# Router of the expert layer moved one step ahead: logits, sigmoid and top-2 pipelined across steps, with the exponential on GpSimd

A Trainium2 kernel in raw Bass, reviewed for correctness before it was run.

## The reference

~~~python
import numpy as np
import jax
import jax.numpy as jnp
def _softmax(x, axis=-1):
    return jax.nn.softmax(x, axis=axis)
def _gelu(x):
    return jax.nn.gelu(x, approximate=True)
def _silu(x):
    return jax.nn.silu(x)
def _sigmoid(x):
    return jax.nn.sigmoid(x)
def _layernorm(x, axis=-1, eps=1e-05):
    m = jnp.mean(x, axis=axis, keepdims=True)
    v = jnp.var(x, axis=axis, keepdims=True)
    return (x - m) / jnp.sqrt(v + eps)
def _scatter_add(tgt, idx, src, axis=0):
    return tgt.at[idx].add(src)
def _segment_sum(src, seg, n):
    return jax.ops.segment_sum(src, seg, n)
kernel_name = 'mk_adaln_d1_jaxref_r8_816e53'
def setup_inputs(seed: int=0):
    np.random.seed(seed)
    _w = jnp.asarray
    def _L0_attn_setup():
        import jax, jax.numpy as jnp
        import numpy as np
        D_MODEL, D_K, D_V, N_HEADS = (128, 64, 64, 16)
        B, T = (4, 256)
        def _xavier(key, shape, gain):
            fan_in, fan_out = (shape[0], shape[1])
            a = gain * np.sqrt(6.0 / (fan_in + fan_out))
            return jax.random.uniform(key, shape, jnp.float32, -a, a)
        key = jax.random.key(seed)
        ks = jax.random.split(key, 6)
        H, dk, dv, d = (N_HEADS, D_K, D_V, D_MODEL)
        return {'x': jax.random.normal(ks[0], (B, T, d), jnp.float32), 'W_q': _xavier(ks[1], (d, H * dk), 0.1), 'W_k': _xavier(ks[2], (d, H * dk), 0.1), 'W_v': _xavier(ks[3], (d, H * dv), 0.1), 'W_gate': _xavier(ks[4], (d, H * dk), 0.01), 'b_gate': jnp.full((H * dk,), 3.0, jnp.float32), 'W_o': _xavier(ks[5], (H * dv, d), 0.1)}
    _L0_attn_in = _L0_attn_setup()
    def _L0_ffn_setup():
        import jax, jax.numpy as jnp
        import numpy as np
        B, S, H = (2, 256, 128)
        E_ROUTED = 8
        TOP_K = 2
        I = 256
        key = jax.random.key(seed)
        ks = jax.random.split(key, 9)
        s = 0.02
        return {'x': jax.random.normal(ks[0], (B, S, H), dtype=jnp.float32), 'shared_gate': jax.random.normal(ks[1], (I, H), dtype=jnp.float32) * s, 'shared_up': jax.random.normal(ks[2], (I, H), dtype=jnp.float32) * s, 'shared_down': jax.random.normal(ks[3], (H, I), dtype=jnp.float32) * s, 'gate_w': jax.random.normal(ks[4], (E_ROUTED, H, I), dtype=jnp.float32) * s, 'up_w': jax.random.normal(ks[5], (E_ROUTED, H, I), dtype=jnp.float32) * s, 'down_w': jax.random.normal(ks[6], (E_ROUTED, I, H), dtype=jnp.float32) * s, 'router_w': jax.random.normal(ks[7], (E_ROUTED, H), dtype=jnp.float32) * s, 'routing_bias': jnp.zeros((E_ROUTED,), dtype=jnp.float32)}
    _L0_ffn_in = _L0_ffn_setup()
    _L0_c = _w((lambda *s: np.random.randn(*s).astype(np.float32) * 0.05)(32, 128))
    _L0_wmod = _w((lambda *s: np.random.randn(*s).astype(np.float32) * 0.05)(128, 6 * 128) * 128 ** (-0.5))
    _d = {'L0_attn_x': _L0_attn_in['x'], 'L0_attn_W_q': _L0_attn_in['W_q'], 'L0_attn_W_k': _L0_attn_in['W_k'], 'L0_attn_W_v': _L0_attn_in['W_v'], 'L0_attn_W_gate': _L0_attn_in['W_gate'], 'L0_attn_b_gate': _L0_attn_in['b_gate'], 'L0_attn_W_o': _L0_attn_in['W_o'], 'L0_ffn_shared_gate': _L0_ffn_in['shared_gate'], 'L0_ffn_shared_up': _L0_ffn_in['shared_up'], 'L0_ffn_shared_down': _L0_ffn_in['shared_down'], 'L0_ffn_gate_w': _L0_ffn_in['gate_w'], 'L0_ffn_up_w': _L0_ffn_in['up_w'], 'L0_ffn_down_w': _L0_ffn_in['down_w'], 'L0_ffn_router_w': _L0_ffn_in['router_w'], 'L0_ffn_routing_bias': _L0_ffn_in['routing_bias'], 'L0_c': _L0_c, 'L0_wmod': _L0_wmod}
    _x0 = _d['L0_attn_x']
    _d['L0_attn_x'] = jax.random.normal(jax.random.fold_in(jax.random.key(seed), 1), (32, 256, 128), dtype=_x0.dtype)
    del _x0
    return _d
def reference(L0_attn_x, L0_attn_W_q, L0_attn_W_k, L0_attn_W_v, L0_attn_W_gate, L0_attn_b_gate, L0_attn_W_o, L0_ffn_shared_gate, L0_ffn_shared_up, L0_ffn_shared_down, L0_ffn_gate_w, L0_ffn_up_w, L0_ffn_down_w, L0_ffn_router_w, L0_ffn_routing_bias, L0_c, L0_wmod):
    def _L0_attn_ref(x, W_q, W_k, W_v, W_gate, b_gate, W_o):
        import jax, jax.numpy as jnp
        import numpy as np
        D_MODEL, D_K, D_V, N_HEADS = (128, 64, 64, 16)
        B, T = (4, 256)
        def _xavier(key, shape, gain):
            fan_in, fan_out = (shape[0], shape[1])
            a = gain * np.sqrt(6.0 / (fan_in + fan_out))
            return jax.random.uniform(key, shape, jnp.float32, -a, a)
        Bn, Tn, d = x.shape
        H, dk, dv = (N_HEADS, D_K, D_V)
        q = (x @ W_q).reshape(Bn, Tn, H, dk)
        k = (x @ W_k).reshape(Bn, Tn, H, dk)
        v = (x @ W_v).reshape(Bn, Tn, H, dv)
        a = jax.nn.sigmoid(x @ W_gate + b_gate).reshape(Bn, Tn, H, dk)
        def step(S, qkva):
            q_t, k_t, v_t, a_t = qkva
            S = a_t[..., None] * S + k_t[..., None] * v_t[..., None, :]
            o_t = jnp.einsum('bhk,bhkv->bhv', q_t, S)
            return (S, o_t)
        S0 = jnp.zeros((Bn, H, dk, dv), x.dtype)
        qs = jnp.moveaxis(q, 1, 0)
        ks_ = jnp.moveaxis(k, 1, 0)
        vs = jnp.moveaxis(v, 1, 0)
        as_ = jnp.moveaxis(a, 1, 0)
        _, outs = jax.lax.scan(step, S0, (qs, ks_, vs, as_))
        out = jnp.moveaxis(outs, 0, 1).reshape(Bn, Tn, H * dv)
        return out @ W_o
    def _L0_ffn_ref(x, shared_gate, shared_up, shared_down, gate_w, up_w, down_w, router_w, routing_bias):
        import jax, jax.numpy as jnp
        import numpy as np
        B, S, H = (2, 256, 128)
        E_ROUTED = 8
        TOP_K = 2
        I = 256
        b, s, h = x.shape
        shared = jnp.einsum('bsi,hi->bsh', jax.nn.silu(jnp.einsum('bsh,ih->bsi', x, shared_gate)) * jnp.einsum('bsh,ih->bsi', x, shared_up), shared_down)
        logits = jnp.einsum('bsh,eh->bse', x, router_w) + routing_bias
        probs = jax.nn.sigmoid(logits)
        scores, indices = jax.lax.top_k(probs, TOP_K)
        scores = scores / jnp.sum(scores, axis=-1, keepdims=True)
        t = b * s
        xf = x.reshape(t, h)
        idx = indices.reshape(t, TOP_K)
        sc = scores.reshape(t, TOP_K)
        w = jnp.zeros((t, E_ROUTED), dtype=x.dtype)
        w = w.at[jnp.arange(t)[:, None], idx].add(sc)
        g = jax.nn.silu(jnp.einsum('th,ehi->tei', xf, gate_w))
        u = jnp.einsum('th,ehi->tei', xf, up_w)
        combined = jnp.einsum('tei,eih,te->th', g * u, down_w, w)
        return shared + combined.reshape(b, s, h)
    x = L0_attn_x
    mod = (_silu(L0_c) @ L0_wmod).reshape(L0_c.shape[0], 6, 1, -1)
    sa, ca, ga, sb, cb, gb = (mod[:, 0], mod[:, 1], mod[:, 2], mod[:, 3], mod[:, 4], mod[:, 5])
    ga = (2 * (ga >= 0) - 1) * jnp.maximum(jnp.abs(ga), 0.25)
    gb = (2 * (gb >= 0) - 1) * jnp.maximum(jnp.abs(gb), 0.25)
    h = _layernorm(x, axis=-1) * (1 + ca) + sa
    x = x + ga * _L0_attn_ref(h, L0_attn_W_q, L0_attn_W_k, L0_attn_W_v, L0_attn_W_gate, L0_attn_b_gate, L0_attn_W_o)
    h = _layernorm(x, axis=-1) * (1 + cb) + sb
    x = x + gb * _L0_ffn_ref(h, L0_ffn_shared_gate, L0_ffn_shared_up, L0_ffn_shared_down, L0_ffn_gate_w, L0_ffn_up_w, L0_ffn_down_w, L0_ffn_router_w, L0_ffn_routing_bias)
    return x
_drawn_inputs = setup_inputs
def setup_inputs(seed=0):
    import zlib
    import numpy as np
    out = dict(_drawn_inputs(seed))
    spreads = {'L0_attn_b_gate': (3.0, 0.6), 'L0_ffn_routing_bias': (0.0, 0.8)}
    factors = {'L0_attn_W_q': 8.0,
     'L0_attn_W_k': 8.0,
     'L0_attn_W_v': 8.0,
     'L0_attn_W_gate': 35.54,
     'L0_attn_W_o': 8.0,
     'L0_ffn_shared_gate': 8.0,
     'L0_ffn_shared_up': 8.0,
     'L0_ffn_shared_down': 8.0,
     'L0_ffn_gate_w': 8.0,
     'L0_ffn_up_w': 8.0,
     'L0_ffn_down_w': 8.0,
     'L0_ffn_router_w': 8.0,
     'L0_c': 8.0,
     'L0_wmod': 8.0}
    for name, (base, spread) in spreads.items():
        noise = np.random.default_rng([zlib.crc32(name.encode()), seed]).standard_normal(out[name].shape)
        drawn = base * np.exp(spread * noise) if base else spread * noise
        out[name] = jnp.asarray(drawn.astype(out[name].dtype))
    for name, factor in factors.items():
        out[name] = (out[name] * factor).astype(out[name].dtype)
    return out
~~~

## The kernel before

This version passed the check below.

Parts that the change does not touch are left out, as marked.

~~~python
import concourse.bass as bass
from concourse import mybir
from contextlib import ExitStack
B, T, D = 32, 256, 128
HEADS, DK = 16, 64
P = 128
PAIRS = HEADS * DK // P
CHUNKS = T // P
TILES = B * T // P
E, TOP = 8, 2
I = 256
IT = I // P
NE = E + 1
STEP = 512
ST = STEP // P
STEPS = B * T // STEP
EPS = 1e-5
GATE_FLOOR = 0.25
GROWTH_MAX = 1e30
GROWTH_CAP = 1e31
def block_kernel(nc, x, W_q, W_k, W_v, W_gate, b_gate, W_o, shared_gate, shared_up, shared_down,
                 gate_w, up_w, down_w, router_w, routing_bias, c, wmod, out):
    f32, f32r, i32, u32 = mybir.dt.float32, mybir.dt.float32r, mybir.dt.int32, mybir.dt.uint32
    ALU, ACT, AX = mybir.AluOpType, mybir.ActivationFunctionType, mybir.AxisListType
# ... lines 25 to 28 left out
    with ctx:
        def sb(name, shape, dt=f32):
            return ctx.enter_context(nc.sbuf_tensor(name, shape, dt))
        def sem(name):
            return ctx.enter_context(nc.semaphore(name))
        gate_rows_dram = nc.dram_tensor("gate_rows_dram", [B, 2, D], f32, kind="Internal").ap()
# ... lines 35 to 82 left out
        F = sb("F", [P, 2, T])
        G = sb("G", [P, 2, T])
        kt = sb("kt", [P, 2, T])
        qz = sb("qz", [P, 2, CHUNKS, 2, P])
        kx = sb("kx", [P, 2, P])
        A = sb("A", [P, 2, 2, 3, P])
        y_sb = sb("y_sb", [P, CHUNKS, D])
        grown = sb("grown", [P, 2])
        lg = sb("lg", [P, ST, E])
        lg_e = sb("lg_e", [P, ST, E])
        lg_1 = sb("lg_1", [P, ST, E])
        pr = sb("pr", [P, ST, E])
        top = sb("top", [P, ST, 8])
        top_i = sb("top_i", [P, ST, 8], u32)
        top_f = sb("top_f", [P, ST, TOP])
        tsum = sb("tsum", [P, ST])
        trec = sb("trec", [P, ST])
        score = sb("score", [P, ST, TOP])
        pick = sb("pick", [P, TOP, ST, E])
        wts = sb("wts", [P, ST, E])
        seq = lambda first, width: shared[:, first:first + width]
        wst = seq(0, 512).rearrange("p (m n) -> p m n", m=4)
        seq_qk, seq_a, seq_v = seq(512, 512), seq(1024, 256), seq(1280, 256)
        seq_kv, seq_S, seq_qS = seq(1536, 256), seq(1792, 256), seq(2048, 256)
        seq_o = seq(2304, 2048).rearrange("p (g t) -> p g t", g=PAIRS)
        spread, place = seq(4352, P), seq(4480, P)
        flag_p = sb("flag_p", [P, 1])
        ones = sb("ones", [P, 1])
        flag = sb("flag", [1, 1], i32)
        reverse = sb("reverse", [P, P])
        band = sb("band", [P, P + DK])
        banks = [ctx.enter_context(nc.psum_tensor(f"bank{n}", [P, 512], f32)) for n in range(8)]
        QK, Z, SD, SX, O, M = banks[0:2], banks[2], banks[3:5], banks[5], banks[6], banks[7]
        V = M
        GU, DN, M2, R = [banks[0:2], banks[2:4]], banks[4:6], banks[6], banks[7]
        s_c, s_wmod, s_rows, s_x, s_w, s_misc, s_gu_in = (sem(n) for n in (
            "c_loaded", "wmod_loaded", "rows_loaded", "x_loaded", "w_loaded", "misc_loaded", "gu_loaded"))
        s_ident, s_const = sem("ident_ready"), sem("consts_ready")
        s_ce, s_cs, s_cT_ps, s_cT = sem("c_exp"), sem("c_silu"), sem("cT_psum"), sem("cT_ready")
        s_mod_ps, s_mod = sem("mod_psum"), sem("mod_ready")
        s_grow_ps, s_grow, s_grow_out, s_gbc = sem("grow_psum"), sem("grow_ready"), sem("grow_stored"), sem("gates_loaded")
        s_rows_ps, s_rowsT = sem("rows_psum"), sem("rowsT_ready")
        s_sh_ps, s_sh = sem("shared_psum"), sem("shared_copied")
        s_wsplit, s_gusplit = sem("w_split"), sem("gu_split")
        s_veps = sem("variance_eps")
        s_st, s_hh, s_gm, s_rt, s_pk = (sem(n) for n in (
            "stats_ready", "h_high", "growth_seen", "routing_step", "pick_step"))
        s_dve = sem("vector_step")
        s_pool = sem("pool_step")
        s_mv, s_rs, s_xn, s_T, s_hf, s_hl = (sem(n) for n in (
            "moments_ready", "rstd_ready", "xn_ready", "xT_psum", "h_ready", "h_split"))
        s_z, s_qk, s_te, s_a, s_kt, s_qt, s_kx = (sem(n) for n in (
            "z_psum", "qk_psum", "tanh_exp", "gates_ready", "k_scaled", "q_scaled", "k_across"))
        s_sd, s_sx, s_am, s_ax, s_av, s_o = (sem(n) for n in (
            "diag_psum", "across_psum", "diag_masked", "across_copied", "o_psum", "o_copied"))
        s_vp, s_v, s_y, s_ys, s_xu = (sem(n) for n in (
            "v_psum", "v_copied", "y_psum", "y_copied", "x_updated"))
        s_fg, s_th, s_at = sem("products_scanned"), sem("tanh_ready"), sem("gate_ready")
# ... lines 141 to 157 left out
        def _(sp):
# ... lines 159 to 167 left out
            sp.dma_start(ga_all[:, 4:6, :].rearrange("p i h -> p (i h)"), shared_down).then_inc(s_misc, 16)
            sp.dma_start(rbias[:, :], routing_bias.rearrange("(a e) -> a e", a=1).broadcast_to([P, E])).then_inc(s_misc, 16)
            sp.dma_start(wo[:, :, :], W_o.rearrange("(g p) d -> p g d", p=P)).then_inc(s_misc, 16)
            sp.dma_start(xs[:, 2:TILES, :], x_tiles[:, 2:TILES, :]).then_inc(s_x, 16)
            sp.dma_start(down[:, 1:NE, :, :].rearrange("p e i d -> p (e i) d"),
                         down_w.rearrange("e (i p) d -> p (e i) d", p=P)).then_inc(s_misc, 16)
            sp.wait_ge(s_wsplit, 1)
            sp.dma_start(stage_gu[:, 1:NE, 0, :], gate_w.rearrange("e h i -> h e i")).then_inc(s_gu_in, 16)
            sp.dma_start(stage_gu[:, 1:NE, 1, :], up_w.rearrange("e h i -> h e i")).then_inc(s_gu_in, 16)
            sp.wait_ge(s_grow, 1)
            sp.dma_start(gate_rows_dram, grow[:, :, :]).then_inc(s_grow_out, 16)
            sp.wait_ge(s_grow_out, 16)
            sp.wait_ge(s_sh_ps, 3)
            for k, g in enumerate((ga_all, gb_all)):
                rows = gate_rows_dram[:, k, :].rearrange("(a b) d -> a b d", a=1)
                sp.dma_start(g[:, :, :], rows.broadcast_to([P, B, D])).then_inc(s_gbc, 16)
            with growing(sp):
                sp.wait_ge(s_xu, B + 1)
# ... lines 186 to 191 left out
        def _(pool):
            g = nc.gpsimd
            for credited in (s_sx, s_ys, s_am, s_ax, s_o, s_xu, s_fin, s_cb, s_add, s_fo):
                pool.sem_inc(credited, 1)
            g.memset(ident[:, :], 0.0).then_inc(s_pool, 1)
            g.memset(causal[:, :], 1.0).then_inc(s_pool, 1)
            pool.wait_ge(s_pool, 2)
            g.affine_select(out=ident[:, :], in_=ident[:, :], compare_op=ALU.not_equal, fill=1.0,
                            base=0, pattern=[[-1, P]], channel_multiplier=1).then_inc(s_ident, 1)
            g.affine_select(out=causal[:, :], in_=causal[:, :], compare_op=ALU.is_ge, fill=0.0,
                            base=0, pattern=[[1, P]], channel_multiplier=-1).then_inc(s_const, 1)
            g.iota(iota8[:, :], pattern=[[1, E]], base=0, channel_multiplier=0,
                   allow_small_or_imprecise_dtypes=True).then_inc(s_const, 1)
            g.memset(qz[:, :, :, :, :], 0.0).then_inc(s_const, 1)
            g.memset(A[:, :, :, :, :], 0.0).then_inc(s_const, 1)
            g.memset(neg_half[:, :], -0.5).then_inc(s_pool, 1)
            g.memset(ones[:, :], 1.0).then_inc(s_pool, 1)
            g.memset(cap[:, :], GROWTH_CAP).then_inc(s_const, 1)
            g.memset(grown[:, :], 0.0).then_inc(s_const, 1)
            pool.wait_ge(s_pool, 4)
            def alone(semaphore, count):
                count = count if isinstance(count, int) else pool.to_reg(count)
                pool.wait_ge(s_ident, 1)
                pool.wait_ge(semaphore, count)
            def inverse_std(moments, n_tiles, count, signal):
                alone(moments, count)
                g.tensor_scalar(veps[:, 0:n_tiles], mv[:, 0:n_tiles, 1], EPS, None, ALU.add).then_inc(s_veps, 1)
                pool.wait_ge(s_veps, count if moments is s_mv else count + B)
                g.tensor_tensor(rstd[:, 0:n_tiles], veps[:, 0:n_tiles], neg_half[:, 0:n_tiles], ALU.pow).then_inc(signal, 1)
            def gates(n, par):
                alone(s_th, n)
                g.tensor_scalar(ga_t[:, par, :], th[:, par, :], 0.5, 0.5, ALU.mult, ALU.add).then_inc(s_at, 1)
                alone(s_te, n)
                g.tensor_scalar(gi_t[:, par, :], ex[:, par, :], 1.0, 1.0, ALU.mult, ALU.add).then_inc(s_a, 1)
            def body(b, last):
                for p in range(PAIRS):
                    if not (last and p == PAIRS - 1):
                        gates(b * PAIRS + p + 2, (p + 1) % 2)
                    if p == 3 and not last:
                        inverse_std(s_mv, CHUNKS, b + 2, s_rs)
                pool.wait_ge(s_ys, b + 2)
                if last:
                    pool.wait_ge(s_gbc, 32)
                gate = ga_all[:, ds(b, 1), :].broadcast_to([P, CHUNKS, D])
                g.tensor_tensor(y_sb[:, :, :], y_sb[:, :, :], gate, ALU.mult).then_inc(s_pool, 1)
                pool.wait_ge(s_pool, b + 5)
                rows = xs[:, ds(b * CHUNKS, CHUNKS), :]
                g.tensor_tensor(rows, rows, y_sb[:, :, :], ALU.add).then_inc(s_xu, 1)
            inverse_std(s_mv, CHUNKS, 1, s_rs)
            gates(1, 0)
            pool.wait_ge(s_gbc, 32)
            with pool.Fori(0, B - 1) as b:
                body(b, False)
            body(B - 1, True)
            with growing(pool):
                g.memset(reverse[:, :], 0.0).then_inc(s_fc, 1)
                g.memset(band[:, :], 0.0).then_inc(s_fc, 1)
                pool.wait_ge(s_fc, 2)
                for h in range(2):
                    half = reverse[:, h * DK:(h + 1) * DK]
                    g.affine_select(out=half, in_=half, compare_op=ALU.not_equal, fill=1.0,
                                    base=-((h + 1) * DK - 1), pattern=[[1, DK]], channel_multiplier=1).then_inc(s_fc, 1)
                    column = (h + 1) * DK - 1
                    pool.wait_ge(s_fc, 2 * h + 3)
                    g.memset(band[h * DK:(h + 1) * DK, column:column + 1], 1.0).then_inc(s_fc, 1)
                    pool.wait_ge(s_fc, 2 * h + 4)
                with pool.Fori(0, B) as b:
                    alone(s_fmv, b + 1)
                    g.tensor_scalar(veps[:, 0:CHUNKS], mv[:, 0:CHUNKS, 1], EPS, None, ALU.add).then_inc(s_fve, 1)
                    pool.wait_ge(s_fve, b + 1)
                    g.tensor_tensor(rstd[:, 0:CHUNKS], veps[:, 0:CHUNKS], neg_half[:, 0:CHUNKS], ALU.pow).then_inc(s_frs, 1)
            inverse_std(s_mv2, ST, 1, s_rs2)
            def expert_step(j, last):
                for e in range(1, NE):
                    pool.wait_ge(s_cb, j * NE + e + 2)
                    if e > 1:
                        pool.wait_ge(s_add, j * E + e)
                    g.tensor_tensor(acc[:, :, :], acc[:, :, :], part[:, e % 2, :, :], ALU.add).then_inc(s_add, 1)
                    if e == 4 and not last:
                        inverse_std(s_mv2, ST, j + 2, s_rs2)
                pool.wait_ge(s_add, j * E + E + 1)
                gate = gb_all[:, ds(j * (STEP // T), STEP // T), :].rearrange("p (b a) d -> p b a d", a=1).broadcast_to([P, STEP // T, CHUNKS, D])
                a4 = acc[:, :, :].rearrange("p (b a) d -> p b a d", a=CHUNKS)
                g.tensor_tensor(a4, a4, gate, ALU.mult).then_inc(s_pool, 1)
                pool.wait_ge(s_pool, j + B + 5)
                rows = xs[:, ds(j * ST, ST), :]
                g.tensor_tensor(rows, rows, acc[:, :, :], ALU.add).then_inc(s_fin, 1)
            with pool.Fori(0, STEPS - 1) as j:
                expert_step(j, False)
            expert_step(STEPS - 1, True)
        @block.scalar
        def _(sc):
            a = nc.scalar
            sc.wait_ge(s_c, 16)
            a.activation(c_e[:, :], c_in[:, :], ACT.Exp, scale=-1.0).then_inc(s_ce, 1)
            sc.wait_ge(s_rowsT, 1)
            a.activation(half_bg[:, :], bgT[:, :], ACT.Copy, scale=0.5)
            a.activation(neg_bg[:, :], bgT[:, :], ACT.Copy, scale=-1.0).then_inc(s_const, 1)
            sc.wait_ge(s_const, 7)
            def modulate(shift, b):
                return mod[:, shift + 1, ds(b, 1)], mod[:, shift, ds(b, 1)]
            def tanh_exp(n, p, par):
                sc.wait_ge(s_z, n)
                a.activation(th[:, par, :], Z[:, 0:T], ACT.Tanh, scale=0.5, bias=half_bg[:, p:p + 1]).then_inc(s_th, 1)
                a.activation(ex[:, par, :], Z[:, 0:T], ACT.Exp, scale=-1.0, bias=neg_bg[:, p:p + 1]).then_inc(s_te, 1)
            def copy_v(n, half, chunk):
                sc.wait_ge(s_vp, n)
                a.activation(v_sb[:, chunk, half * 512:(half + 1) * 512], V[:, :], ACT.Copy).then_inc(s_v, 1)
            def h_attention(b, n):
                sc.wait_ge(s_T, n)
                scale, shift = modulate(0, b)
                a.activation(h_full[:, 0:T], M[:, 0:T], ACT.Identity, scale=scale, bias=shift).then_inc(s_hf, 1)
            def copy_o(n, p):
                sc.wait_ge(s_av, n)
                a.activation(oT[:, p, :], O[:, 0:T], ACT.Copy).then_inc(s_o, 1)
            def body(b, last):
                for p in range(PAIRS):
# ... lines 309 to 316 left out
                    if p == 7 and not last:
                        copy_v(b * 4 + 5, 0, 0)
                    sc.wait_ge(s_sx, n + 1)
                    a.activation(A[:, p % 2, :, 1, :], SX[:, 0:2 * P].rearrange("p (h t) -> p h t", h=2),
                                 ACT.Copy).then_inc(s_ax, 1)
# ... lines 322 to 325 left out
                copy_o(b * PAIRS + PAIRS, PAIRS - 1)
                sc.wait_ge(s_y, b + 1)
                sc.wait_ge(s_xu, b + 1)
                a.activation(y_sb[:, :, :], M[:, 0:CHUNKS * D].rearrange("p (c d) -> p c d", c=CHUNKS),
                             ACT.Copy).then_inc(s_ys, 1)
            sc.wait_ge(s_mod, 1)
            h_attention(0, 1)
            sc.wait_ge(s_sh, 1)
            sc.wait_ge(s_gusplit, 2)
            tanh_exp(1, 0, 0)
            copy_v(1, 0, 0)
# ... lines 337 to 340 left out
            with growing(sc):
                with sc.Fori(0, B) as b:
                    sc.wait_ge(s_fT, b + 1)
                    scale, shift = modulate(0, b)
                    a.activation(h_full[:, 0:T], M[:, 0:T], ACT.Identity, scale=scale, bias=shift).then_inc(s_fh, 1)
                    with sc.Fori(0, PAIRS) as p:
                        sc.wait_ge(s_fp, b * PAIRS + p + 1)
                        a.activation(seq_a, QK[1][:, 0:T], ACT.Tanh, scale=0.5, bias=half_bg[:, ds(p, 1)]).then_inc(s_fa, 1)
            def h_experts(j, n):
                sc.wait_ge(s_T2, n)
                for k in range(STEP // T):
                    scale, shift = modulate(2, j * (STEP // T) + k)
                    ins = a.activation(h_full[:, k * T:(k + 1) * T], M2[:, k * T:(k + 1) * T], ACT.Identity,
                                       scale=scale, bias=shift)
                ins.then_inc(s_hf2, 1)
            def silus(j, e):
                for i in range(IT):
                    u = j * NE * IT + e * IT + i + 1
                    sc.wait_ge(s_g, u)
                    a.activation(silu[:, i, :], GU[i][0][:, :], ACT.Silu).then_inc(s_silu, 1)
            def scale_down(j, e):
                sc.wait_ge(s_dn, j * NE + e + 1)
                bank = DN[e % 2][:, :].rearrange("p (n d) -> p n d", n=ST)
                if e == 0:
                    sc.wait_ge(s_fin, j + 1)
                    a.activation(acc[:, :, :], bank, ACT.Copy).then_inc(s_cb, 1)
                    return
                if e == 1:
                    sc.wait_ge(s_wt, j + 1)
                else:
                    sc.wait_ge(s_add, j * E + e - 1)
                for n in range(ST):
                    ins = a.activation(part[:, e % 2, n, :], bank[:, n, :], ACT.Copy, scale=wts[:, n, e - 1:e])
                ins.then_inc(s_cb, 1)
            def expert_step(j, last):
                silus(j, 0)
                sc.wait_ge(s_lg, j + 1)
                a.activation(lg_e[:, :, :], lg[:, :, :], ACT.Exp, scale=-1.0).then_inc(s_le, 1)
                for e in range(1, NE):
                    silus(j, e)
                    if e == NE - 1 and not last:
                        h_experts(j + 1, j + 2)
                    scale_down(j, e - 1)
                scale_down(j, NE - 1)
            h_experts(0, 1)
            with sc.Fori(0, STEPS - 1) as j:
                expert_step(j, False)
            expert_step(STEPS - 1, True)
        @block.vector
        def _(dve):
            v = nc.vector
            own = [0]
            def then(ins):
                own[0] += 1
                ins.then_inc(s_dve, 1)
                dve.wait_ge(s_dve, own[0])
            dve.wait_ge(s_ce, 1)
            then(v.tensor_scalar(c_e[:, :], c_e[:, :], 1.0, None, ALU.add))
            then(v.reciprocal(c_s[:, :], c_e[:, :]))
            v.tensor_tensor(c_s[:, :], c_s[:, :], c_in[:, :], ALU.mult).then_inc(s_cs, 1)
            dve.wait_ge(s_cT_ps, 1)
            v.tensor_copy(cT[:, :], QK[0][:, 0:B]).then_inc(s_cT, 1)
# ... lines 403 to 415 left out
            v.scalar_tensor_tensor(grow[:, :, :].rearrange("b k d -> b (k d)"), gsign[:, :, :].rearrange("b k d -> b (k d)"),
                                   -1.0, grow[:, :, :].rearrange("b k d -> b (k d)"), ALU.add, ALU.mult).then_inc(s_grow, 1)
            dve.wait_ge(s_rows_ps, 1)
            v.tensor_copy(bgT[:, :], SD[0][:, 0:PAIRS]).then_inc(s_rowsT, 1)
            v.tensor_copy(rwT[:, :], SD[0][:, PAIRS:PAIRS + E]).then_inc(s_rowsT, 1)
            def alone(semaphore, count):
                count = count if isinstance(count, int) else dve.to_reg(count)
                dve.wait_ge(s_ident, 1)
                dve.wait_ge(semaphore, count)
            def moments(tile0, n_tiles, base, signal):
                for n in range(n_tiles):
                    rows = xs[:, ds(tile0 + n, 1), :].rearrange("p a d -> p (a d)")
                    st = v.bn_stats(stats[:, n, :], rows)
                st.then_inc(s_st, 1)
                alone(s_st, base)
                for n in range(n_tiles):
                    ag = v.bn_aggr(mv[:, n, :], stats[:, n, :])
                ag.then_inc(signal, 1)
            def normalise(tile0, n_tiles, ready, count, signal):
                dve.wait_ge(ready, count)
                for n in range(n_tiles):
                    rows = xs[:, ds(tile0 + n, 1), :].rearrange("p a d -> p (a d)")
                    ins = v.tensor_scalar(xn[:, n, :], rows, mv[:, n, 0:1], rstd[:, n:n + 1], ALU.subtract, ALU.mult)
                ins.then_inc(signal, 1)
            def split_h(width, ready, count, signal):
                dve.wait_ge(ready, count)
                v.tensor_copy(h_hi[:, 0:width], h_full[:, 0:width]).then_inc(s_hh, 1)
                dve.wait_ge(s_hh, count if ready is s_hf else count + B)
                v.tensor_tensor(h_lo[:, 0:width], h_full[:, 0:width], h_hi[:, 0:width].bitcast(f32),
                                ALU.subtract).then_inc(signal, 1)
# ... lines 446 to 459 left out
            def products(n, par):
# ... lines 461 to 465 left out
                for k in range(CHUNKS):
                    cols = slice(k * P, (k + 1) * P)
                    ins = v.tensor_tensor_scan(G[:, par, cols], gi_t[:, par, cols], cap[:, :], 1.0, ALU.mult, ALU.min)
                ins.then_inc(s_fg, 1)
                dve.wait_ge(s_fg, n)
                dve.wait_ge(s_qk, n)
                v.tensor_tensor(kt[:, par, :], QK[par][:, T:2 * T], G[:, par, :], ALU.mult).then_inc(s_kt, 1)
                for h in range(2):
                    rows = slice(h * DK, (h + 1) * DK)
                    ins = v.tensor_tensor(qz[rows, par, :, h, :],
                                          QK[par][rows, 0:T].rearrange("p (c t) -> p c t", c=CHUNKS),
                                          F[rows, par, :].rearrange("p (c t) -> p c t", c=CHUNKS), ALU.mult)
                ins.then_inc(s_qt, 1)
                dve.wait_ge(s_kt, n)
                v.tensor_scalar(kx[:, par, :], kt[:, par, 0:P], F[:, par, P - 1:P], None, ALU.mult).then_inc(s_kx, 1)
                ends = G[:, par, :].rearrange("p (c t) -> p c t", c=CHUNKS)[:, :, P - 1]
                v.tensor_tensor(grown[:, :], grown[:, :], ends, ALU.max).then_inc(s_gm, 1)
            def body(b, last):
                for p in range(PAIRS):
# ... lines 485 to 504 left out
            body(B - 1, True)
            dve.wait_ge(s_gm, B * PAIRS)
            v.tensor_tensor(flag_p[:, :], grown[:, 0:1], grown[:, 1:2], ALU.max).then_inc(s_gm, 1)
            dve.wait_ge(s_gm, B * PAIRS + 1)
            v.tensor_scalar(flag_p[:, :], flag_p[:, :], GROWTH_MAX, None, ALU.is_ge).then_inc(s_gflag, 1)
            dve.wait_ge(s_fps, 1)
            v.tensor_scalar(flag[:, :], R[0:1, 0:1], 1.0, None, ALU.min).then_inc(s_flag, 1)
            with growing(dve):
                dve.wait_ge(s_xr, 16)
                dve.wait_ge(s_fc, 6)
                v.memset(kx[:, 0, :], 0.0).then_inc(s_fz, 1)
                with dve.Fori(0, B) as b:
# ... lines 517 to 525 left out
                    with dve.Fori(0, PAIRS) as p:
                        n = b * PAIRS + p + 1
                        cols = ds(p * P, P)
                        v.tensor_tensor(wst, w_hi[:, :, cols].bitcast(f32), w_lo[:, :, cols].bitcast(f32), ALU.add).then_inc(s_fw, 1)
                        dve.wait_ge(s_fp, n)
                        v.tensor_copy(seq_qk, QK[0][:, :]).then_inc(s_fq, 1)
                        dve.wait_ge(s_fa, n)
                        v.tensor_copy(seq_v, QK[1][:, T:2 * T]).then_inc(s_fq, 1)
                        v.tensor_scalar(seq_a, seq_a, 0.5, 0.5, ALU.mult, ALU.add).then_inc(s_fq, 1)
                        with dve.Fori(0, DK) as i:
                            m = (b * PAIRS + p) * DK + i + 1
# ... lines 537 to 541 left out
                            dve.wait_ge(s_fb, m)
                            v.tensor_tensor(seq_kv, V[:, 0:T], seq_qk[:, T:2 * T], ALU.mult).then_inc(s_fv, 1)
                            dve.wait_ge(s_fv, m * 2 - 1)
                            v.tensor_tensor_scan(seq_S, seq_a, seq_kv, 0.0, ALU.mult, ALU.add).then_inc(s_fv, 1)
                            dve.wait_ge(s_fv, m * 2)
                            v.tensor_tensor(seq_qS, seq_S, seq_qk[:, 0:T], ALU.mult).then_inc(s_fqs, 1)
                        dve.wait_ge(s_fcl, n)
                        v.tensor_copy(seq_o[:, ds(p, 1), :].rearrange("p a t -> p (a t)"), O[:, 0:T]).then_inc(s_fot, 1)
                    dve.wait_ge(s_fy, b + 1)
                    v.tensor_tensor(y_sb[:, :, :], M[:, 0:CHUNKS * D].rearrange("p (c d) -> p c d", c=CHUNKS),
                                    ga_all[:, ds(b, 1), :].broadcast_to([P, CHUNKS, D]), ALU.mult).then_inc(s_fyg, 1)
                    dve.wait_ge(s_fyg, b + 1)
                    rows = xs[:, ds(b * CHUNKS, CHUNKS), :]
                    v.tensor_tensor(rows, rows, y_sb[:, :, :], ALU.add).then_inc(s_fx, 1)
                dve.wait_ge(s_fx, B)
            dve.wait_ge(s_xu, B + 1)
            moments(0, ST, B + 1, s_mv2)
            normalise(0, ST, s_rs2, 1, s_xn2)
            split_h(STEP, s_hf2, 1, s_hl2)
            dve.wait_ge(s_misc, 96)
            def gate_times_up(j, e):
                for i in range(IT):
                    u = j * NE * IT + e * IT + i + 1
                    dve.wait_ge(s_silu, u)
                    dve.wait_ge(s_u, u)
                    v.tensor_tensor(act[:, e % 2, i, :], GU[i][1][:, :], silu[:, i, :], ALU.mult).then_inc(s_act, 1)
            def chain(count, ins):
                ins.then_inc(s_rt, 1)
                alone(s_rt, count)
            def route(j):
                k = j * 14
                dve.wait_ge(s_le, j + 1)
                chain(k + 1, v.tensor_scalar(lg_1[:, :, :], lg_e[:, :, :], 1.0, None, ALU.add))
                chain(k + 2, v.reciprocal(pr[:, :, :], lg_1[:, :, :]))
                for n in range(ST):
                    chain(k + 3 + n, v.max(top[:, n, :], pr[:, n, :]))
                for n in range(ST):
                    chain(k + 7 + n, v.max_index(top_i[:, n, :], top[:, n, :], pr[:, n, :]))
                chain(k + 11, v.tensor_copy(top_f[:, :, :], top_i[:, :, 0:TOP]))
                chain(k + 12, v.tensor_tensor(tsum[:, :], top[:, :, 0], top[:, :, 1], ALU.add))
                chain(k + 13, v.reciprocal(trec[:, :], tsum[:, :]))
                chain(k + 14, v.tensor_tensor(score[:, :, :], top[:, :, 0:TOP],
                                              trec[:, :].rearrange("p (n a) -> p n a", a=1).broadcast_to([P, ST, TOP]), ALU.mult))
                for t in range(TOP):
                    v.tensor_tensor(pick[:, t, :, :], iota8[:, :].rearrange("p (a e) -> p a e", a=1).broadcast_to([P, ST, E]),
                                    top_f[:, :, t:t + 1].broadcast_to([P, ST, E]), ALU.is_equal).then_inc(s_pk, 1)
                dve.wait_ge(s_pk, j * 4 + 2)
                for t in range(TOP):
                    v.tensor_tensor(pick[:, t, :, :], pick[:, t, :, :],
                                    score[:, :, t:t + 1].broadcast_to([P, ST, E]), ALU.mult).then_inc(s_pk, 1)
                dve.wait_ge(s_pk, j * 4 + 4)
                dve.wait_ge(s_cb, j * NE + 1)
                v.tensor_tensor(wts[:, :, :], pick[:, 0, :, :], pick[:, 1, :, :], ALU.add).then_inc(s_wt, 1)
            def expert_step(j, last):
                gate_times_up(j, 0)
                dve.wait_ge(s_r, j + 1)
                v.tensor_tensor(lg[:, :, :], R[:, 0:ST * E].rearrange("p (n e) -> p n e", n=ST),
                                rbias[:, :].rearrange("p (a e) -> p a e", a=1).broadcast_to([P, ST, E]), ALU.add).then_inc(s_lg, 1)
                for e in range(1, NE):
                    gate_times_up(j, e)
                    if e == 1:
                        route(j)
                    if e == 4 and not last:
                        moments(j * ST + ST, ST, j + B + 2, s_mv2)
                    if e == 6 and not last:
                        normalise(j * ST + ST, ST, s_rs2, j + 2, s_xn2)
                if not last:
                    split_h(STEP, s_hf2, j + 2, s_hl2)
            with dve.Fori(0, STEPS - 1) as j:
                expert_step(j, False)
            expert_step(STEPS - 1, True)
        @block.tensor
        def _(pe):
            t = nc.tensor
            def transpose(dst, src, n):
                return t.transpose(dst, src, ident[0:n, 0:n])
            def three_passes(dst, hi, lo, m_hi, m_lo):
                t.matmul(dst, hi, m_hi, start=True, stop=False)
                t.matmul(dst, hi, m_lo, start=False, stop=False)
                return t.matmul(dst, lo, m_hi, start=False, stop=True)
# ... lines 622 to 643 left out
            last.then_inc(s_sh_ps, 2)
            def xn_transposed(bank, n_tiles, ready, count, signal):
                pe.wait_ge(ready, count)
                for n in range(n_tiles):
                    last = transpose(bank[:, n * P:(n + 1) * P], xn[:, n, :], P)
# ... lines 649 to 655 left out
            def values(half, chunk):
                cols, rows = slice(half * 512, (half + 1) * 512), slice(chunk * P, (chunk + 1) * P)
                t.matmul(V[:, :], h_hi[:, rows], w_hi[:, 3, cols], start=True, stop=False)
                t.matmul(V[:, :], h_hi[:, rows], w_lo[:, 3, cols], start=False, stop=False)
                t.matmul(V[:, :], h_lo[:, rows], w_hi[:, 3, cols], start=False, stop=True).then_inc(s_vp, 1)
            def scores(n, par):
                pe.wait_ge(s_kt, n)
# ... lines 663 to 669 left out
                t.matmul(SX[:, 0:2 * P], kx[:, par, :], qz[:, par, 1, :, :].rearrange("p h t -> p (h t)"),
                         start=True, stop=True).then_inc(s_sx, 1)
            def attend(n, p, par):
                pe.wait_ge(s_am, n + 1)
# ... lines 674 to 736 left out
            pe.wait_ge(s_ys, B + 1)
            t.matmul(R[0:1, 0:1], flag_p[:, :], ones[:, :], start=True, stop=True).then_inc(s_fps, 1)
            with growing(pe):
                pe.wait_ge(s_fz, 1)
                with pe.Fori(0, B) as b:
                    xn_transposed(M, CHUNKS, s_fxn, b + 1, s_fT)
                    with pe.Fori(0, PAIRS) as p:
# ... lines 744 to 751 left out
                        with pe.Fori(0, DK) as i:
                            m = (b * PAIRS + p) * DK + i + 1
                            pe.wait_ge(s_fs, m)
                            t.matmul(V[:, 0:T], spread, seq_v, start=True, stop=True).then_inc(s_fb, 1)
                            pe.wait_ge(s_fqs, m)
                            t.matmul(O[:, 0:T], place, seq_qS, start=False, stop=False).then_inc(s_fo, 1)
                        t.matmul(O[:, 0:T], kx[:, 0, :], seq_v, start=False, stop=True).then_inc(s_fcl, 1)
                    pe.wait_ge(s_fot, b * PAIRS + PAIRS)
                    for k in range(CHUNKS):
                        for p in range(PAIRS):
                            last = t.matmul(M[:, k * D:(k + 1) * D], seq_o[:, p, k * P:(k + 1) * P], wo[:, p, :],
                                            start=(p == 0), stop=(p == PAIRS - 1))
                    last.then_inc(s_fy, 1)
            xn_transposed(M2, ST, s_xn2, 1, s_T2)
            def gate_up(j, e):
                for i in range(IT):
                    u = j * NE * IT + e * IT + i + 1
                    cols = slice(i * P, (i + 1) * P)
                    if e > 0:
                        pe.wait_ge(s_act, u - 2)
                    for m, signal in ((0, s_g), (1, s_u)):
                        three_passes(GU[i][m][:, :], gu_hi[:, e, m, cols], gu_lo[:, e, m, cols],
                                     h_hi[:, :], h_lo[:, :]).then_inc(signal, 1)
            def down_project(j, e):
                pe.wait_ge(s_act, j * NE * IT + (e + 1) * IT)
                pe.wait_ge(s_cb, j * NE + max(e - 1, 0) + 1)
                for n in range(ST):
                    for i in range(IT):
                        last = t.matmul(DN[e % 2][:, n * D:(n + 1) * D], act[:, e % 2, i, n * P:(n + 1) * P],
                                        down[:, e, i, :], start=(i == 0), stop=(i == IT - 1))
                last.then_inc(s_dn, 1)
            def expert_step(j, last):
                pe.wait_ge(s_hl2, j + 1)
                gate_up(j, 0)
                for n in range(ST):
                    ins = t.matmul(R[:, n * E:(n + 1) * E], h_full[:, n * P:(n + 1) * P], rwT[:, :], start=True, stop=True)
                ins.then_inc(s_r, 1)
                for e in range(1, NE):
                    gate_up(j, e)
                    down_project(j, e - 1)
                if not last:
                    xn_transposed(M2, ST, s_xn2, j + 2, s_T2)
                down_project(j, NE - 1)
            with pe.Fori(0, STEPS - 1) as j:
                expert_step(j, False)
            expert_step(STEPS - 1, True)
_INS = ['L0_attn_x', 'L0_attn_W_q', 'L0_attn_W_k', 'L0_attn_W_v', 'L0_attn_W_gate', 'L0_attn_b_gate', 'L0_attn_W_o',
        'L0_ffn_shared_gate', 'L0_ffn_shared_up', 'L0_ffn_shared_down', 'L0_ffn_gate_w', 'L0_ffn_up_w',
        'L0_ffn_down_w', 'L0_ffn_router_w', 'L0_ffn_routing_bias', 'L0_c', 'L0_wmod']
def kernel(**inputs):
    import numpy as _np
    import concourse.bacc as _bacc
    from concourse.bass_utils import run_bass_kernel_spmd as _run
    nc = _bacc.Bacc("TRN2", target_bir_lowering=False, num_devices=1)
    arrays, args = {}, []
    for name in _INS:
        a = _np.ascontiguousarray(inputs[name])
        arrays[f"in_{name}_dram"] = a
        args.append(nc.dram_tensor(f"in_{name}_dram", a.shape, mybir.dt.from_np(a.dtype), kind="ExternalInput").ap())
    args.append(nc.dram_tensor("out_0_dram", (B, T, D), mybir.dt.float32, kind="ExternalOutput").ap())
# ... lines 812 to 815 left out
~~~

## The change

The expert phase should stop alternating between the Exp and Silu tables on the scalar engine, and routing should leave the start of each step. The router matmul, logits and sigmoid for step j+1 run late in step j, with exp(-x) computed on GpSimd as a power of e^-1. The top-2 choice, scores and weights are spread between the gate-times-up products of experts 0 and 1. One semaphore with eight counts per step replaces the long chain of waits, and the moments, normalisation and transposes for the next step start earlier.

~~~diff
--- before.py
+++ after.py
@@ -1,4 +1,5 @@
+import math
 import concourse.bass as bass
 from concourse import mybir
 from contextlib import ExitStack
 B, T, D = 32, 256, 128
@@ -88,8 +89,9 @@
         A = sb("A", [P, 2, 2, 3, P])
         y_sb = sb("y_sb", [P, CHUNKS, D])
         grown = sb("grown", [P, 2])
         lg = sb("lg", [P, ST, E])
+        inv_e = sb("inv_e", [P, ST, E])
         lg_e = sb("lg_e", [P, ST, E])
         lg_1 = sb("lg_1", [P, ST, E])
         pr = sb("pr", [P, ST, E])
         top = sb("top", [P, ST, 8])
@@ -105,8 +107,9 @@
         seq_qk, seq_a, seq_v = seq(512, 512), seq(1024, 256), seq(1280, 256)
         seq_kv, seq_S, seq_qS = seq(1536, 256), seq(1792, 256), seq(2048, 256)
         seq_o = seq(2304, 2048).rearrange("p (g t) -> p g t", g=PAIRS)
         spread, place = seq(4352, P), seq(4480, P)
+        table = sb("table", [P, 1])
         flag_p = sb("flag_p", [P, 1])
         ones = sb("ones", [P, 1])
         flag = sb("flag", [1, 1], i32)
         reverse = sb("reverse", [P, P])
@@ -124,10 +127,10 @@
         s_rows_ps, s_rowsT = sem("rows_psum"), sem("rowsT_ready")
         s_sh_ps, s_sh = sem("shared_psum"), sem("shared_copied")
         s_wsplit, s_gusplit = sem("w_split"), sem("gu_split")
         s_veps = sem("variance_eps")
-        s_st, s_hh, s_gm, s_rt, s_pk = (sem(n) for n in (
-            "stats_ready", "h_high", "growth_seen", "routing_step", "pick_step"))
+        s_st, s_hh, s_gm, s_rt = (sem(n) for n in (
+            "stats_ready", "h_high", "growth_seen", "routing_step"))
         s_dve = sem("vector_step")
         s_pool = sem("pool_step")
         s_mv, s_rs, s_xn, s_T, s_hf, s_hl = (sem(n) for n in (
             "moments_ready", "rstd_ready", "xn_ready", "xT_psum", "h_ready", "h_split"))
@@ -205,11 +208,12 @@
             g.memset(qz[:, :, :, :, :], 0.0).then_inc(s_const, 1)
             g.memset(A[:, :, :, :, :], 0.0).then_inc(s_const, 1)
             g.memset(neg_half[:, :], -0.5).then_inc(s_pool, 1)
             g.memset(ones[:, :], 1.0).then_inc(s_pool, 1)
+            g.memset(inv_e[:, :, :], math.exp(-1.0)).then_inc(s_pool, 1)
             g.memset(cap[:, :], GROWTH_CAP).then_inc(s_const, 1)
             g.memset(grown[:, :], 0.0).then_inc(s_const, 1)
-            pool.wait_ge(s_pool, 4)
+            pool.wait_ge(s_pool, 5)
             def alone(semaphore, count):
                 count = count if isinstance(count, int) else pool.to_reg(count)
                 pool.wait_ge(s_ident, 1)
                 pool.wait_ge(semaphore, count)
@@ -233,9 +237,9 @@
                 if last:
                     pool.wait_ge(s_gbc, 32)
                 gate = ga_all[:, ds(b, 1), :].broadcast_to([P, CHUNKS, D])
                 g.tensor_tensor(y_sb[:, :, :], y_sb[:, :, :], gate, ALU.mult).then_inc(s_pool, 1)
-                pool.wait_ge(s_pool, b + 5)
+                pool.wait_ge(s_pool, b + 6)
                 rows = xs[:, ds(b * CHUNKS, CHUNKS), :]
                 g.tensor_tensor(rows, rows, y_sb[:, :, :], ALU.add).then_inc(s_xu, 1)
             inverse_std(s_mv, CHUNKS, 1, s_rs)
             gates(1, 0)
@@ -259,22 +263,28 @@
                     alone(s_fmv, b + 1)
                     g.tensor_scalar(veps[:, 0:CHUNKS], mv[:, 0:CHUNKS, 1], EPS, None, ALU.add).then_inc(s_fve, 1)
                     pool.wait_ge(s_fve, b + 1)
                     g.tensor_tensor(rstd[:, 0:CHUNKS], veps[:, 0:CHUNKS], neg_half[:, 0:CHUNKS], ALU.pow).then_inc(s_frs, 1)
+            def logits_exp(n):
+                pool.wait_ge(s_lg, n)
+                g.tensor_tensor(lg_e[:, :, :], inv_e[:, :, :], lg[:, :, :], ALU.pow).then_inc(s_le, 1)
             inverse_std(s_mv2, ST, 1, s_rs2)
+            logits_exp(1)
             def expert_step(j, last):
                 for e in range(1, NE):
                     pool.wait_ge(s_cb, j * NE + e + 2)
                     if e > 1:
                         pool.wait_ge(s_add, j * E + e)
                     g.tensor_tensor(acc[:, :, :], acc[:, :, :], part[:, e % 2, :, :], ALU.add).then_inc(s_add, 1)
-                    if e == 4 and not last:
+                    if e == 1 and not last:
                         inverse_std(s_mv2, ST, j + 2, s_rs2)
+                    if e == 5 and not last:
+                        logits_exp(j + 2)
                 pool.wait_ge(s_add, j * E + E + 1)
                 gate = gb_all[:, ds(j * (STEP // T), STEP // T), :].rearrange("p (b a) d -> p b a d", a=1).broadcast_to([P, STEP // T, CHUNKS, D])
                 a4 = acc[:, :, :].rearrange("p (b a) d -> p b a d", a=CHUNKS)
                 g.tensor_tensor(a4, a4, gate, ALU.mult).then_inc(s_pool, 1)
-                pool.wait_ge(s_pool, j + B + 5)
+                pool.wait_ge(s_pool, j + B + 6)
                 rows = xs[:, ds(j * ST, ST), :]
                 g.tensor_tensor(rows, rows, acc[:, :, :], ALU.add).then_inc(s_fin, 1)
             with pool.Fori(0, STEPS - 1) as j:
                 expert_step(j, False)
@@ -373,17 +383,16 @@
                     ins = a.activation(part[:, e % 2, n, :], bank[:, n, :], ACT.Copy, scale=wts[:, n, e - 1:e])
                 ins.then_inc(s_cb, 1)
             def expert_step(j, last):
                 silus(j, 0)
-                sc.wait_ge(s_lg, j + 1)
-                a.activation(lg_e[:, :, :], lg[:, :, :], ACT.Exp, scale=-1.0).then_inc(s_le, 1)
                 for e in range(1, NE):
                     silus(j, e)
-                    if e == NE - 1 and not last:
+                    if e == 5 and not last:
                         h_experts(j + 1, j + 2)
                     scale_down(j, e - 1)
                 scale_down(j, NE - 1)
             h_experts(0, 1)
+            a.activation(table[:, :], ones[:, :], ACT.Silu)
             with sc.Fori(0, STEPS - 1) as j:
                 expert_step(j, False)
             expert_step(STEPS - 1, True)
         @block.vector
@@ -558,56 +567,72 @@
             moments(0, ST, B + 1, s_mv2)
             normalise(0, ST, s_rs2, 1, s_xn2)
             split_h(STEP, s_hf2, 1, s_hl2)
             dve.wait_ge(s_misc, 96)
-            def gate_times_up(j, e):
-                for i in range(IT):
-                    u = j * NE * IT + e * IT + i + 1
-                    dve.wait_ge(s_silu, u)
-                    dve.wait_ge(s_u, u)
-                    v.tensor_tensor(act[:, e % 2, i, :], GU[i][1][:, :], silu[:, i, :], ALU.mult).then_inc(s_act, 1)
-            def chain(count, ins):
+            def gate_times_up(j, e, i):
+                u = j * NE * IT + e * IT + i + 1
+                dve.wait_ge(s_silu, u)
+                dve.wait_ge(s_u, u)
+                v.tensor_tensor(act[:, e % 2, i, :], GU[i][1][:, :], silu[:, i, :], ALU.mult).then_inc(s_act, 1)
+            def logits(n):
+                dve.wait_ge(s_r, n)
+                v.tensor_tensor(lg[:, :, :], R[:, 0:ST * E].rearrange("p (n e) -> p n e", n=ST),
+                                rbias[:, :].rearrange("p (a e) -> p a e", a=1).broadcast_to([P, ST, E]), ALU.add).then_inc(s_lg, 1)
+            def routed(j, count):
+                alone(s_rt, j * 8 + count)
+            def route_sigmoid(j):
+                dve.wait_ge(s_le, j + 1)
+                v.tensor_scalar(lg_1[:, :, :], lg_e[:, :, :], 1.0, 1.0, ALU.mult, ALU.add).then_inc(s_rt, 1)
+                routed(j, 1)
+                v.reciprocal(pr[:, :, :], lg_1[:, :, :]).then_inc(s_rt, 1)
+                routed(j, 2)
+                for n in range(ST):
+                    ins = v.max(top[:, n, :], pr[:, n, :])
                 ins.then_inc(s_rt, 1)
-                alone(s_rt, count)
-            def route(j):
-                k = j * 14
-                dve.wait_ge(s_le, j + 1)
-                chain(k + 1, v.tensor_scalar(lg_1[:, :, :], lg_e[:, :, :], 1.0, None, ALU.add))
-                chain(k + 2, v.reciprocal(pr[:, :, :], lg_1[:, :, :]))
+            def route_choice(j):
+                routed(j, 3)
                 for n in range(ST):
-                    chain(k + 3 + n, v.max(top[:, n, :], pr[:, n, :]))
-                for n in range(ST):
-                    chain(k + 7 + n, v.max_index(top_i[:, n, :], top[:, n, :], pr[:, n, :]))
-                chain(k + 11, v.tensor_copy(top_f[:, :, :], top_i[:, :, 0:TOP]))
-                chain(k + 12, v.tensor_tensor(tsum[:, :], top[:, :, 0], top[:, :, 1], ALU.add))
-                chain(k + 13, v.reciprocal(trec[:, :], tsum[:, :]))
-                chain(k + 14, v.tensor_tensor(score[:, :, :], top[:, :, 0:TOP],
-                                              trec[:, :].rearrange("p (n a) -> p n a", a=1).broadcast_to([P, ST, TOP]), ALU.mult))
+                    ins = v.max_index(top_i[:, n, :], top[:, n, :], pr[:, n, :])
+                v.tensor_tensor(tsum[:, :], top[:, :, 0], top[:, :, 1], ALU.add).then_inc(s_rt, 1)
+            def route_scores(j):
+                routed(j, 4)
+                v.tensor_copy(top_f[:, :, :], top_i[:, :, 0:TOP])
+                v.reciprocal(trec[:, :], tsum[:, :]).then_inc(s_rt, 1)
+                routed(j, 5)
                 for t in range(TOP):
                     v.tensor_tensor(pick[:, t, :, :], iota8[:, :].rearrange("p (a e) -> p a e", a=1).broadcast_to([P, ST, E]),
-                                    top_f[:, :, t:t + 1].broadcast_to([P, ST, E]), ALU.is_equal).then_inc(s_pk, 1)
-                dve.wait_ge(s_pk, j * 4 + 2)
+                                    top_f[:, :, t:t + 1].broadcast_to([P, ST, E]), ALU.is_equal)
+                v.tensor_tensor(score[:, :, :], top[:, :, 0:TOP],
+                                trec[:, :].rearrange("p (n a) -> p n a", a=1).broadcast_to([P, ST, TOP]), ALU.mult).then_inc(s_rt, 1)
+            def route_weights(j):
+                routed(j, 6)
                 for t in range(TOP):
-                    v.tensor_tensor(pick[:, t, :, :], pick[:, t, :, :],
-                                    score[:, :, t:t + 1].broadcast_to([P, ST, E]), ALU.mult).then_inc(s_pk, 1)
-                dve.wait_ge(s_pk, j * 4 + 4)
+                    ins = v.tensor_tensor(pick[:, t, :, :], pick[:, t, :, :],
+                                          score[:, :, t:t + 1].broadcast_to([P, ST, E]), ALU.mult)
+                    ins.then_inc(s_rt, 1)
+                routed(j, 8)
                 dve.wait_ge(s_cb, j * NE + 1)
                 v.tensor_tensor(wts[:, :, :], pick[:, 0, :, :], pick[:, 1, :, :], ALU.add).then_inc(s_wt, 1)
+            routing = {(0, 0): route_choice, (0, 1): route_scores, (1, 0): route_weights}
+            logits(1)
+            route_sigmoid(0)
             def expert_step(j, last):
-                gate_times_up(j, 0)
-                dve.wait_ge(s_r, j + 1)
-                v.tensor_tensor(lg[:, :, :], R[:, 0:ST * E].rearrange("p (n e) -> p n e", n=ST),
-                                rbias[:, :].rearrange("p (a e) -> p a e", a=1).broadcast_to([P, ST, E]), ALU.add).then_inc(s_lg, 1)
-                for e in range(1, NE):
-                    gate_times_up(j, e)
+                for e in range(NE):
+                    for i in range(IT):
+                        gate_times_up(j, e, i)
+                        if (e, i) in routing:
+                            routing[e, i](j)
+                    if last:
+                        continue
                     if e == 1:
-                        route(j)
-                    if e == 4 and not last:
                         moments(j * ST + ST, ST, j + B + 2, s_mv2)
-                    if e == 6 and not last:
+                    if e == 3:
                         normalise(j * ST + ST, ST, s_rs2, j + 2, s_xn2)
-                if not last:
-                    split_h(STEP, s_hf2, j + 2, s_hl2)
+                    if e == 6:
+                        logits(j + 2)
+                    if e == NE - 1:
+                        split_h(STEP, s_hf2, j + 2, s_hl2)
+                        route_sigmoid(j + 1)
             with dve.Fori(0, STEPS - 1) as j:
                 expert_step(j, False)
             expert_step(STEPS - 1, True)
         @block.tensor
@@ -761,9 +786,15 @@
                         for p in range(PAIRS):
                             last = t.matmul(M[:, k * D:(k + 1) * D], seq_o[:, p, k * P:(k + 1) * P], wo[:, p, :],
                                             start=(p == 0), stop=(p == PAIRS - 1))
                     last.then_inc(s_fy, 1)
+            def router(n):
+                pe.wait_ge(s_hf2, n)
+                for k in range(ST):
+                    ins = t.matmul(R[:, k * E:(k + 1) * E], h_full[:, k * P:(k + 1) * P], rwT[:, :], start=True, stop=True)
+                ins.then_inc(s_r, 1)
             xn_transposed(M2, ST, s_xn2, 1, s_T2)
+            router(1)
             def gate_up(j, e):
                 for i in range(IT):
                     u = j * NE * IT + e * IT + i + 1
                     cols = slice(i * P, (i + 1) * P)
@@ -782,16 +813,15 @@
                 last.then_inc(s_dn, 1)
             def expert_step(j, last):
                 pe.wait_ge(s_hl2, j + 1)
                 gate_up(j, 0)
-                for n in range(ST):
-                    ins = t.matmul(R[:, n * E:(n + 1) * E], h_full[:, n * P:(n + 1) * P], rwT[:, :], start=True, stop=True)
-                ins.then_inc(s_r, 1)
                 for e in range(1, NE):
                     gate_up(j, e)
                     down_project(j, e - 1)
-                if not last:
-                    xn_transposed(M2, ST, s_xn2, j + 2, s_T2)
+                    if e == 4 and not last:
+                        xn_transposed(M2, ST, s_xn2, j + 2, s_T2)
+                    if e == 6 and not last:
+                        router(j + 2)
                 down_project(j, NE - 1)
             with pe.Fori(0, STEPS - 1) as j:
                 expert_step(j, False)
             expert_step(STEPS - 1, True)
~~~

## The check

The check is the build for the chip, then a run in the instruction-level simulator with its race detector on. The run must end, and the outputs must be finite and agree with the reference within bounds. The ways it can end:

A. it passes
B. a data race: two accesses to the same memory (SBUF, PSUM or DRAM) that nothing orders, a PSUM bank conflict among them
C. a semaphore race: a wait that different increments can meet, or an increment or clear that is not ordered with a wait and can change what the wait sees
D. deadlock or hang: instructions wait on each other for ever, whether the build finds the cycle, the simulator stops, or the run times out
E. NaN or inf turns up in an output or on the way
F. wrong values: finite, but they differ from the reference by more than the check allows
G. a read of memory that was never written or still holds another tile's data, or an access out of bounds
H. the build refuses the kernel: no space, an operand or instruction that the hardware rules do not allow, or a check of the builder such as low-precision accumulation
I. the chip stops the program with an error

## The review, before the run

**Credits and counts.**
- `s_pool` now has five setup increments. The attention trip reaches 5+b+1 (`b + 6`) and the expert step 5+B+j+1 (`j + B + 6`). Both match.
- `s_rt` rises once each for `lg_1`, `pr`, the last `max`, `tsum`, `trec` and `score`. It rises twice for `pick`, because `ins.then_inc` is inside that loop. That is 8 per step, which fits `j * 8 + count`.
- `s_r`, `s_lg` and `s_le` each rise once before the loop and once per non-last step, giving 16 in all. The last consumer, `route_sigmoid(STEPS-1)`, runs at j = STEPS-2.

**Waits dropped on the vector engine.**
- `max_index` has no increment. `top_f` reads `top_i` after `routed(j, 4)`, which the later `tsum` raises.
- This relies on in-order completion on one engine. `moments` already relies on it: only the last `bn_stats` signals before every `bn_aggr`.
- `pick`, `top_f` and the first three `max` use the same pattern. Every true read-after-write has a wait in between.

**`h_full`.**
- `h_experts(j+1)` overwrites it at e==5 of step j, after `s_T2 >= j+2`.
- The tensor engine raises that count after `router(j+1)` of the previous step and after its wait `s_hl2 >= j+1`. Both old readers are therefore done.
- `router(j+2)` and `split_h` only read it, each after `s_hf2 >= j+2`.

**PSUM.**
- R (bank 7): `router(j+2)` follows `s_hl2 >= j+1`, and the vector engine's `logits(j+1)` precedes that increment.
- `router(1)` follows `s_xn2 >= 1`, which comes after the vector engine's read of `R[0:1, 0:1]`.
- M2 (bank 6): the transposes at e==4 follow `s_hl2 >= j+1`, so `h_experts(j)` has finished reading. R and M2 share no bank with GU or DN.

**`lg` and `lg_e`.**
- `logits(j+2)` overwrites `lg` after `route_sigmoid(j)` waited for `s_le >= j+1`, so GpSimd has read it.
- GpSimd overwrites `lg_e` only after `s_lg >= j+2`, which comes after the vector engine consumed the old value.

**`wts`, `mv`, `rstd`, `xn`.**
- `wts` still waits for `s_cb >= j * NE + 1`, which covers `scale_down(j-1, 8)`.
- `mv` and `rstd` turn over through `s_mv2` and `s_rs2`.
- `xn` is rewritten at e==3. By then the vector engine has seen `s_u` from matmuls later than the old transposes.

**Deadlock, in one step.**
- Add 1 on GpSimd needs `scale_down(j,1)`, which needs `s_wt`, raised at (1,0).
- `inverse_std` needs the moments from e==1. Normalisation at e==3 feeds the transposes at e==4, then `h_experts` at e==5, `router` at e==6 and `logits` at e==6.
- GpSimd holds after add 5 for `s_lg`. `scale_down(7)` needs only add 5 (`j * E + 6` with one credit), so the scalar engine reaches it.
- `scale_down(8)` needs add 6, which follows `logits_exp`. Neither `router(j+2)` nor `logits(j+2)` waits for add 6, so there is no cycle.
- `route_sigmoid(j+1)` comes after `split_h`, so `s_hl2` is not held back by it.

**Initialisation.**
- `inv_e` is fully written and covered by `pool.wait_ge(s_pool, 5)`.
- The table preload reads `ones` after `s_T2 >= 1`, which descends from that same wait. `table` has no reader.
- `rbias` is covered by the `s_misc` wait before `logits(1)`.

**Operands.** `ALU.pow` on GpSimd tensor_tensor is already used for `rstd`, with the base first, so `inv_e ** lg` is exp(-lg). No operand of it is in PSUM.

**Numerics.** fp32 e^-1 is off by about 2e-8 relative, so logits near 8 give about 1.5e-7 in the exponential. Only a near tie between second and third choice could flip. Over 8192 tokens that is an expected count of a few hundredths at most.

**Space.** The change adds 132 bytes per partition. The full allocation is not visible, so this cannot be closed exactly.

**Least trust:** the thinned routing chain, where `max_index` and `top_f` rest on same-engine completion order, then the near-tie sensitivity of the new exponential.

Chances: A 0.88, B 0.03, C 0.01, D 0.02, E 0.005, F 0.025, G 0.005, H 0.02, I 0.005.

Forecast: A

## The result

The version passed the check.

## Which parts matter

Each of these was run through the same check:

- the change without its part at lines 765 to 793 (from `xn_transposed(M2, ST, s_xn2, 1, s_T2)`) of the kernel before: deadlocked ("DeadlockException: Deadlock detected! / simulate(): machine quiescent with 17 timeline(s) still parked — deadlock: /   core 0 I-1766: parked on SemWait { wait: SyncWait { sync_type: semaphore, id: 171, ant_name: Some("silu_ready"), wait_mode: sem_ge_reg, wait_value: None, wait_reg: Some("DVE_tmp_1763") }, receive_overhead_ns: 11 }")

## Why

The change moves work between engines, so the new positions on the four compute engines depend on one another. The run with a part left out shows this for the tensor engine.

**Place of the transposes and the router matmul (tested together).** The run without the tensor engine's part puts `xn_transposed(M2, ST, s_xn2, j + 2, s_T2)` back behind the expert loop and deadlocks on `silu_ready`. The code gives this cycle for step 0:

- The scalar engine issues `silus(0, 5)`, which brings `s_silu` to 12. It then enters `h_experts(1, 2)` and waits for `s_T2` to reach 2. `silus(0, 6)` comes later in its code.
- The vector engine has finished u = 12. It waits at `dve.wait_ge(s_silu, u)` with u = 13.
- The tensor engine passes `gate_up(0, 6)` and `down_project(0, 5)`. At `gate_up(0, 7)`, u = 15, it waits for `s_act` to reach 13, which the vector engine raises after its own wait. The transposes that would raise `s_T2` come after the loop.

The tool names only the `silu_ready` wait. The other two waits are read from the code. In the passing version the transposes stand at `e == 4`, ahead of `gate_up(j, 5)` and so ahead of the `silus(j, 5)` that precedes the scalar engine's wait. They need `normalise` at e == 3, which needs `inverse_std` after add 1, which needs moments at e == 1. What each link needs from the other engines stands ahead of the transposes and of the scalar engine's wait in their code.

**GpSimd's new wait.** `logits_exp(j + 2)` holds GpSimd after add 5 until `logits(j + 2)`. That needs `router(j + 2)` at e == 6. The path to it uses `scale_down(j, 4)` at most, which needs add 2. On the other engines `scale_down(j, 8)` is the first to wait for add 6, and nothing before the logits needs it.

**Bank R.** `router(j + 2)` must not overwrite R before `logits(j + 1)` has read it. For j ≥ 1 that read stands before the `split_h` that raises `s_hl2` to j + 1. For j = 0 it does not: `split_h(STEP, s_hf2, 1, s_hl2)` comes before `logits(1)`. There the order comes from `pe.wait_ge(s_act, u - 2)` in `gate_up(0, 1)`, since the vector engine's first product follows `logits(1)`. The router's own wait `pe.wait_ge(s_hf2, n)` gives it too: `h_experts(1, 2)` follows the transposes of step 0, which follow step 0's `normalise`, and that follows `logits(1)` on the vector engine.

**`h_full`.** `h_experts(j + 1)` overwrites it after `s_T2` reaches j + 2. In tensor engine order that follows `router(j + 1)` and `pe.wait_ge(s_hl2, j + 1)`, so both readers of the old values are done.

**Counts.** `s_rt` gets 3 increments in `route_sigmoid`, 1 in `route_choice`, 2 in `route_scores` and 2 in `route_weights`. That is 8, as `j * 8 + count` assumes. `s_pool` has five setup increments, so the attention wait is `b + 6`. Left at `b + 5`, the first wait would be met before the multiply it should wait for (not run).

**Numbers.** `inv_e` is filled with `math.exp(-1.0)` and waited for through `pool.wait_ge(s_pool, 5)`. `ALU.pow` takes base first, as the existing `rstd` line does. The pass shows that the result stays within bounds on the inputs used.

**Not settled.** The other parts were not run separately. The numerical margin is not shown, nor how many tokens lie near a tie between second and third expert.

## On a chip

The routing chain signals only the last of several vector instructions, as with `top_i` under the `tsum` increment. The Trainium skill's page on VectorE perf modes reports stale reads between two adjacent dependent instructions without a semaphore, and, in the cases measured, none with a semaphore or one intervening instruction, which this code has. The accuracy of `ALU.pow` on the chip's GpSimd rests on nothing shown.

## The review in hindsight

The forecast was right. What decided it was walking one step across the engines: "Normalisation at e==3 feeds the transposes at e==4, then `h_experts` at e==5, `router` at e==6 and `logits` at e==6." The run without the tensor engine's part breaks exactly that chain and deadlocks.

One step has a real gap. For R the review says "`router(j+2)` follows `s_hl2 >= j+1`, and the vector engine's `logits(j+1)` precedes that increment." This is false for j = 0: `split_h(STEP, s_hf2, 1, s_hl2)` stands before `logits(1)`. The order exists anyway, for one through `pe.wait_ge(s_act, u - 2)` in `gate_up(0, 1)`, but the review did not show it. The prologue needed its own check, apart from the steady loop.

## What to carry to other kernels

When work for the next step is moved into the current one, check every engine's new position together: here the other engines' moves without the tensor engine's deadlocked. For each wait, find the increment that meets it and confirm that nothing ahead of that increment in its engine's code depends on what follows the wait. Trace the prologue and first trip separately, because an order that holds in the steady loop may come from a different semaphore there.
